# A change to a kernel

A Trainium2 kernel in raw Bass. Each change is traced through the code before it is run; then its result is given, and at the end why.

## The inputs

From the reference program:

~~~python
kernel_name = 'mk_seq_postln_d2_jaxref_r4_341c7e'
~~~

The reference program's inputs, by name, type and shape:

~~~text
L0_attn_x: float32 [4, 512, 512]
L0_attn_qk_w: float32 [512, 512]
L0_attn_vg_w: float32 [1024, 512]
L0_attn_o_w: float32 [512, 512]
L0_attn_a_w: float32 [16, 512]
L0_attn_b_w: float32 [16, 512]
L0_attn_b_bias: float32 [16]
L0_attn_beta_bias: float32 [16]
L0_attn_A_log: float32 [16]
L0_attn_dt_bias: float32 [16]
L0_attn_q_conv_w: float32 [256, 1, 4]
L0_attn_k_conv_w: float32 [256, 1, 4]
L0_attn_v_conv_w: float32 [512, 1, 4]
L0_ffn_gate_weight: float32 [8, 512]
L0_ffn_gate_up_weights: float32 [8, 704, 512]
L0_ffn_down_weights: float32 [8, 512, 352]
L0_ffn_shared_gate_up: float32 [1408, 512]
L0_ffn_shared_down: float32 [512, 704]
L1_attn_in_proj_w: float32 [2048, 512]
L1_attn_conv_w: float32 [1024, 4]
L1_attn_conv_b: float32 [1024]
L1_attn_x_proj_w: float32 [160, 1024]
L1_attn_dt_proj_w: float32 [1024, 128]
L1_attn_dt_proj_b: float32 [1024]
L1_attn_A_log: float32 [1024, 16]
L1_attn_D: float32 [1024]
L1_attn_out_proj_w: float32 [512, 1024]
L1_ffn_W_up: float32 [2048, 512]
L1_ffn_W_gate: float32 [2048, 512]
L1_ffn_W_down: float32 [512, 2048]
~~~

## The kernel

This version passes the check below. Parts that the changes do not touch are left out, as marked.

~~~python
from contextlib import ExitStack
import numpy as np
import concourse.bass as bass
from concourse import mybir
F32 = mybir.dt.float32
F32R = mybir.dt.float32r
BF16 = mybir.dt.bfloat16
U32 = mybir.dt.uint32
ALU = mybir.AluOpType
ACT = mybir.ActivationFunctionType
AX_X = mybir.AxisListType.X
ds = bass.ds
P = 128
B, T, D = 4, 512, 512
KT = D // P
NTOK = B * T
H, DK, DV = 16, 16, 32
CH = 16
NCH = T // CH
HG = 2
TL = HG * B
# ... lines 22 to 28 left out
SC = NC0 - EC
# ... lines 30 to 50 left out
def build(nc, a, out):
    ctx = ExitStack()
    with ctx:
# ... lines 54 to 60 left out
        def rview(at, size, pat=None, **kw):
            nr[0] += 1
            with nc.sbuf_tensor(f"skip{nr[0]}", [P, at], F32), nc.sbuf_tensor(f"r{nr[0]}", [P, size], F32R) as v:
                pass
            v = v[:]
# ... lines 66 to 73 stand in the diff
        hal = [rview(at, 512) for at in (45056, 45568, 38912, 39424)]
        SET_AT = (8192, 25856)
        whi = [rview(at, WALL) for at in SET_AT]
        wlo = [rview(at + WALL, WALL) for at in SET_AT]
        xbh = rview(23296, 1024, "p (u k t) -> p u k t", u=2, k=KT)
        xbl = rview(24320, 1024, "p (u k t) -> p u k t", u=2, k=KT)
        ath = rview(38912, 768, "p (u m) -> p u m", u=2)
        atl = rview(39680, 768, "p (u m) -> p u m", u=2)
        txh = rview(17664, 2048, "p (k t) -> p k t", k=KT)
# ... lines 83 to 89 left out
        ar = sb("arena", [P, 47104])
        def view(at, size, pat=None, **kw):
            v = ar[:, at:at + size]
            return v.rearrange(pat, **kw) if pat else v
        x = view(0, 8192, "p (k t) -> p k t", k=KT)
        KQ = view(0, 8192, "p (s l t) -> p s l t", s=2, l=TL)
        QT = view(8192, 4096, "p (l t) -> p l t", l=TL)
# ... lines 97 to 99 left out
        MT = view(20480, 4096, "p (l t) -> p l t", l=TL)
# ... lines 101 to 106 left out
        EX = 36864
# ... lines 108 to 115 left out
        KX = view(EX, 2048, "p (s l m) -> p s l m", s=2, l=TL)
        QX = view(EX + 2048, 2048, "p (s l m) -> p s l m", s=2, l=TL)
# ... lines 118 to 124 stand in the diff
        rinv = vtok[0:64, 2:4, 256:512]
        def gram_slot(b, n):
            if b == B - 1:
                at = qks[:, n % 4]
            else:
                at = (QT[:, B - 1], QT[:, TL - 1], KQ[:, 0, B - 1], KQ[:, 0, TL - 1])[n % 4]
            return at.rearrange("p (c m) -> p c m", c=4)
        def key_rows(b, i):
            return acc[:, i] if b == B - 1 else KQ[:, 1, i * B + B - 1]
        dec = sb("dec", [P, 4, TL * NCH])
# ... lines 135 to 143 left out
        small = sb("small", [P, 64])
# ... lines 145 to 174 left out
        psum = ctx.enter_context(nc.psum_tensor("psum", [P, 8, 512], F32))
        g_scr = scratch("g_scr", (B, P, 4 * T))
# ... lines 177 to 198 left out
        def wait(eng, name, n):
            eng.wait_ge(s[name], base.get(name, 0) + n)
        for new, old, at in (
                ("vt_mm", "gt_mm", B), ("vnt_ok", "gt_row", B), ("tp_ok", "sq_ok", B), ("s_mm", "nrm_mm", B),
                ("stt_ok", "std_ok", B), ("vd_ok", "rinv_ok", B), ("ab_in2", "xload", 64), ("ab_in3", "wload", 48),
                ("kd_in0", "m_out", 16 * B), ("kd_in1", "v_in", 256), ("dvx", "bc_mm", 4 * B),
                ("xt_mm", "conv_mm", NQKV * B), ("xt_ok", "first_ok", NQKV * B), ("rk_mm", "gt_mm", B + 2 * NCH), ("sl_ok", "gt_row", B + 2 * NCH),
# ... lines 206 to 215 stand in the diff
            renew(new, old, at)
        ring = [("r", 0, 0)]
# ... lines 218 to 226 left out
        def ring_wait(pe, *tile):
# ... lines 228 to 237 left out
            elif kind == "k":
                pe.wait_ge(s["kc_ok"], 2 * b + i + 1)
            else:
                pe.wait_ge(s["g_free"], 2 + 8 * b + (4 if kind == "v" else 0) + i + 1)
        lnsq = tmpA[:]
# ... lines 243 to 254 stand in the diff
        ha = [view(at, 512) for at in (37120, 25344, 44032, 44544)]
        XT = view(8192, 8192, "p (t c) -> p t c", t=NTOK // P)
# ... lines 257 to 260 left out
        ob = view(40448, 2048, "p (u r c) -> p u r c", u=2, r=2)
        G = [view(at, 4096, "p (t i c) -> p t i c", t=4, i=2) for at in (8192, 12288, 8192, 21248)]
        ytk = view(39936, 2048, "p (u c) -> p u c", u=4)
        rt = view(37632, 256)
        r_e4 = view(33536, 128, "p (t e) -> p t e", t=NTOK // P)
        r_top = rt[:, 32:64].rearrange("p (t e) -> p t e", t=4)
        r_ixf = rt[:, 64:96].rearrange("p (t e) -> p t e", t=4)
        r_lg = rt[:, 96:128].rearrange("p (t e) -> p t e", t=4)
        r_sum = rt[:, 128:144]
        NT = NTOK // P
        hot = view(46080, 256, "p (i t e) -> p i t e", i=2, t=NT)
        both = view(46336, 128, "p (t e) -> p t e", t=NT)
# ... lines 273 to 301 left out
        ta = view(12288, 1024, "p (s t) -> p s t", s=2)
# ... lines 303 to 319 stand in the diff
            pe.wait_ge(s["ln_sq"], q + 1)
            for k in range(KT):
                for r, t in zip(rowq, colq):
                    ins = nc.tensor.matmul(psum[r, 7, 0:P], onesd[:, 0:32], lnsq[:, k, t], start=(k == 0), stop=(k == KT - 1))
            ins.then_inc(s["ln_var"], 1)
        def root_rows_act(act, q):
            act.wait_ge(s["ln_var"], q + 1)
            nc.scalar.activation(lnstd[:, 0:P], psum[:, 7, 0:P], ACT.Sqrt, bias=epsc[:, 3:4], scale=1.0 / 256).then_inc(s["ln_std"], 1)
        def inverse_rows_dve(dve, q):
            dve.wait_ge(s["ln_std"], q + 1)
            if q:
                wait(dve, "ln_b", 4 * q)
            nc.vector.reciprocal(lnrs[:, 0:P], lnstd[:, 0:P]).then_inc(s["ln_c2"], 1)
        def spread_rows_pe(pe, q):
            pe.wait_ge(s["ln_c2"], q + 1)
            for n, r in enumerate(rowq):
                if n >= 2:
                    wait(pe, "ln_b", 4 * q + n - 1)
                nc.tensor.matmul(psum[:, 6 + n % 2, colq[n // 2]], onesd[r, :], lnrs[r, 0:P], start=True, stop=True).then_inc(s["ln_b"], 1)
        def apply_rows_dve(dve, q):
            xb = x[:, :, q * T:(q + 1) * T].rearrange("p k (h w t) -> p k h w t", h=2, w=2)
            wait(dve, "ln_b", 4 * q + 4)
            for w in range(2):
                rs = psum[:, 6 + w, 0:2 * P].rearrange("p (h t) -> p h t", h=2).unsqueeze(1).broadcast_to([P, KT, 2, P])
                ins = nc.vector.tensor_tensor(xb[:, :, :, w], xb[:, :, :, w], rs, ALU.mult)
            ins.then_inc(s["ln_done"], 1)
# ... lines 346 to 348 left out
        def square_act(act, q):
            act.wait_ge(s["ln_c"], q + 1)
            nc.scalar.activation(lnsq, x[:, :, (q % B) * T:(q % B + 1) * T], ACT.Square).then_inc(s["ln_sq"], 1)
# ... lines 352 to 357 left out
        def center_dve(dve, q):
            v = nc.vector
            xb = x[:, :, (q % B) * T:(q % B + 1) * T]
            dve.wait_ge(s["ln_mean"], q + 1)
            v.tensor_tensor(xb, xb, psum[:, 7].unsqueeze(1).broadcast_to([P, KT, T]), ALU.subtract).then_inc(s["ln_c"], 1)
# ... lines 363 to 368 left out
        def apply_scale_dve(dve, q):
            xb = x[:, :, (q % B) * T:(q % B + 1) * T]
            dve.wait_ge(s["ln_c2"], q + 1)
            nc.vector.tensor_tensor(xb, xb, lnrs.unsqueeze(1).broadcast_to([P, KT, T]), ALU.mult).then_inc(s["ln_done"], 1)
# ... lines 373 to 375 left out
        def mean_pe(pe, q):
            mm = nc.tensor.matmul
            pe.wait_ge(s["x_ok"], q + 1)
            xb = x[:, :, (q % B) * T:(q % B + 1) * T]
# ... lines 380 to 404 left out
        def moe_sync(sp):
# ... lines 406 to 425 left out
            def tokens(k):
                u = k % 2
                if k >= 2:
                    wait(sp, "bx_mm", 2 * (k - 1))
                sp.dma_start(xr[:, u], x_scr[BLK * k:BLK * k + BLK].rearrange("(r p) c -> p r c", p=P)).then_inc(s[f"xr_in{u}"], 16)
# ... lines 431 to 491 left out
        def scan_sync(sp):
# ... lines 493 to 495 left out
            def load(kind, b, i):
                n = slot_of(kind, b, i)
                sp.wait_ge(s["cw_used"], n + 1)
                src = a["inw"][:, i + 4 * (kind == "z")] if kind != "out" else a["outw"][:, i]
# ... lines 500 to 627 left out
        def moe_act(act):
# ... lines 629 to 645 left out
            def tile_out(t):
                wait(act, "xt_mm", t + 1)
                cp(XT[:, t], psum[:, 7]).then_inc(s["xt_ok"], 1)
            def hi(k, j):
# ... lines 650 to 654 left out
                if k >= 2 and j in (0, 2):
                    wait(act, ("bu_mm", None, "bd_mm")[j], 2 * (k - 1))
# ... lines 657 to 668 left out
            def act_hi(h):
                wait(act, "bt_mm", h + 1)
                if h >= 2:
                    wait(act, "bd_mm", h - 1)
                cp(ath[:, h % 2], psum[:, 7, 0:384]).then_inc(s["bah_ok"], 1)
            def rows_out(h):
                k = h // 2
                wait(act, "bd_mm", h + 1)
# ... lines 677 to 679 left out
            def scale_rows(i):
# ... lines 681 to 683 left out
                    wait(act, "ct_mm", i - 3)
                for w, o in ((0, ytk[:, t]), (1, G[b][:, t, 1])):
# ... lines 686 to 699 stand in the diff
            for h in range(NH):
                nx = h // 2 + 1
# ... lines 702 to 716 left out
            for n in range(NA, NS2):
                silu(n)
                round_h(n)
                b, part = norm_of(n)
# ... lines 721 to 728 left out
        def scan_act(act):
            act.sem_inc(s["dt_ok"], 2)
# ... lines 731 to 881 left out
            for t, part in (("dn", 0), ("gu", 2), ("gu", 3), ("dn", 1)):
                to, name, done = (tdn, "dn1", "td_in") if t == "dn" else (tgu, "gu1", "tg_in")
                act.dma_start(to[part].rearrange("p c m -> p (c m)" if t == "dn" else "p c w m -> p (c w m)"),
                              a[name][:, 4096 * part:4096 * part + 4096]).then_inc(s[f"{done}{part}"], 16)
        def weight_part_sync(sp, k):
            w, h = divmod(k // 2, 4)
            if w < 2:
# ... lines 889 to 900 stand in the diff
            def silu(n):
# ... lines 902 to 907 left out
            def round_h(n):
                act.wait_ge(s["t_act"], n + 3)
                act.wait_ge(s["t_dn"], n + 1)
                nc.scalar.copy(tah[n % 4], ta[:, n % 2]).then_inc(s["th_ok"], 1)
            def round_x(b, i):
                k = slice(2 * i, 2 * i + 2)
                nc.scalar.copy(txh[:, k], x[:, k, b * T:(b + 1) * T]).then_inc(s["xh_ok"], 1)
            act.wait_ge(s["z_ok"], NDT * B)
            act.wait_ge(s["ln_done"], 2 * B + 1)
# ... lines 917 to 938 left out
            for i in range(2):
                half = slice(256 * i, 256 * i + 256)
                act.wait_ge(s["ln_c"], q + 1 + i)
                nc.scalar.activation(lnsq[:, :, half], x[:, :, q % B * T + 256 * i:q % B * T + 256 * i + 256], ACT.Square).then_inc(s["ln_sq"], 1)
            for i in range(2):
                half = slice(256 * i, 256 * i + 256)
                act.wait_ge(s["ln_var"], q + 1 + i)
                nc.scalar.activation(lnstd[:, half], psum[:, 7 - i, 0:256], ACT.Sqrt, bias=epsc[:, 1:2]).then_inc(s["ln_std"], 1)
        def route_dve(dve, b, ch):
            v = nc.vector
            tb = slice(4 * b, 4 * b + 4)
            dve.wait_ge(s["lg_mm"], b + 1)
            ch.link(v.tensor_copy(r_lg, psum[:, 6, 0:32].rearrange("p (t e) -> p t e", t=4)))
            for t in range(4):
                ch.link(v.max(r_top[:, t], r_lg[:, t]))
                ch.link(v.max_index(r_ix[:, t], r_top[:, t], r_lg[:, t]))
            v.tensor_tensor(r_e4[:, tb], r_top, r_top[:, :, 0:1].broadcast_to([P, 4, E]), ALU.subtract).then_inc(s["rt_d"], 1)
            ch.link(v.tensor_copy(r_ixf, r_ix[:]))
            io = iota8.unsqueeze(1).broadcast_to([P, 4, E])
            for i in range(2):
                ch.link(v.tensor_tensor(hot[:, i, tb], r_ixf[:, :, i:i + 1].broadcast_to([P, 4, E]), io, ALU.is_equal))
            v.tensor_tensor(both[:, tb], hot[:, 0, tb], hot[:, 1, tb], ALU.add).then_inc(s["mk_ok"], 1)
        def route_weights_dve(dve, ch):
            v = nc.vector
            dve.wait_ge(s["rt_a"], 1)
            ch.link(v.tensor_reduce(r_sum, r_e4, AX_X, ALU.add))
            ch.link(v.reciprocal(wtop[:, 0], r_sum))
            ch.link(v.tensor_tensor(wtop[:, 1], r_e4[:, :, 1], wtop[:, 0], ALU.mult))
        def slots_dve(dve, ch):
# ... lines 968 to 989 left out
            ch.link(v.tensor_tensor(own, hot, tot_t.unsqueeze(1).broadcast_to([P, 2, NT, E]), ALU.mult))
            slotf = cum.rearrange(flat)[:, 0:2 * NT]
            ch.link(v.tensor_reduce(slotf.rearrange("p (i t) -> p i t", i=2), own, AX_X, ALU.add))
# ... lines 993 to 996 left out
            ch.link(v.tensor_reduce(eidf, past, AX_X, ALU.add))
# ... lines 998 to 1006 stand in the diff
                u = n % 4
                dve.wait_ge(s[f"f_gin{u}"], 16 * (n // 4 + 1))
                if n >= 2:
                    dve.wait_ge(s["f_u"], n - 1)
                v.tensor_copy(guh[pair(n)], gu[slot(n)]).then_inc(s["f_gh"], 1)
                dve.wait_ge(s["f_gh"], n + 1)
                v.tensor_tensor(gul[pair(n)], gu[slot(n)], guh[pair(n)].bitcast(F32), ALU.subtract).then_inc(s["f_gs"], 1)
# ... lines 1014 to 1032 left out
            def rest_x(b):
                dve.wait_ge(s["xh_ok"], b + 1)
                v.tensor_tensor(xl[b], x[:, :, b * T:(b + 1) * T], xh[b].bitcast(F32), ALU.subtract).then_inc(s["xl_ok"], 1)
            def add_shared(b):
                xb = x[:, :, b * T:(b + 1) * T]
# ... lines 1038 to 1040 left out
                v.tensor_tensor(xb, xb, psum[:, 0:4], ALU.add).then_inc(s["sx_ok" if b < B - 1 else "x_ok"], 1)
# ... lines 1042 to 1053 left out
            def act_lo(h):
                wait(dve, "bah_ok", h + 1)
                if h >= 2:
                    wait(dve, "bd_mm", h - 1)
                v.tensor_tensor(atl[:, h % 2], psum[:, 7, 0:384], ath[:, h % 2].bitcast(F32), ALU.subtract).then_inc(s["bal_ok"], 1)
            def act_b(h):
                wait(dve, "bs_ok", h + 1)
                wait(dve, "bu_mm", h + 1)
                if h >= 2:
                    wait(dve, "bt_mm", h - 1)
                v.tensor_tensor(hact[:, h % 2, 0:FE], hsil[:, h % 2], psum[:, U_BANK[h % 2], 0:FE], ALU.mult).then_inc(s["ba_ok"], 1)
            def add_routed(i):
# ... lines 1066 to 1069 left out
                wait(dve, "ct_mm", i + 1)
                last = t == 3 and b < B - 1
# ... lines 1072 to 1092 stand in the diff
                    add_shared(0)
                for j in {NA - 3: (0,), NA - 2: (1,), NA - 1: (2, 3)}.get(n, ()):
# ... lines 1095 to 1111 left out
            for n in range(NA, NS2):
# ... lines 1113 to 1124 left out
                b, part = norm_of(n)
# ... lines 1126 to 1132 left out
        def residual_dve(dve, q):
            xb = x[:, :, (q % B) * T:(q % B + 1) * T]
            dve.wait_ge(s["y_mm"], q + 1)
            nc.vector.tensor_tensor(xb, xb, psum[:, 0:4], ALU.add).then_inc(s["x_ok"], 1)
            dve.wait_ge(s["x_ok"], q + 1)
            ln_dve(dve, q)
        def residual_tile(dve, b, m):
            xb = x[:, m, b * T:(b + 1) * T]
# ... lines 1141 to 1256 left out
        def ternary_dve(dve):
# ... lines 1258 to 1280 left out
            def residual(b):
                q = 3 * B + b
                xb = x[:, :, b * T:(b + 1) * T]
# ... lines 1284 to 1322 left out
            for m in range(KT):
                xb = x[:, m, q % B * T:q % B * T + T]
# ... lines 1325 to 1327 left out
            for i in range(2):
                xb = x[:, :, q % B * T + 256 * i:q % B * T + 256 * i + 256]
                dve.wait_ge(s["ln_mean"], q + 1 + i)
                v.tensor_tensor(xb, xb, psum[:, 7 - i, 0:256].unsqueeze(1).broadcast_to([P, KT, 256]), ALU.subtract).then_inc(s["ln_c"], 1)
            for i in range(2):
                xb, half = x[:, :, q % B * T + 256 * i:q % B * T + 256 * i + 256], slice(256 * i, 256 * i + 256)
# ... lines 1334 to 1336 left out
                v.tensor_tensor(xb, xb, lnrs[:, half].unsqueeze(1).broadcast_to([P, KT, 256]), ALU.mult).then_inc(s["ln_done"], 1)
        def logits_pe(pe, b):
            pe.wait_ge(s["ln_done"], b + 1)
            if b:
                pe.wait_ge(s["rt_d"], b)
            for t in range(4):
                for k in range(KT):
                    ins = nc.tensor.matmul(psum[:, 6, t * E:(t + 1) * E], x[:, k, b * T + t * P:b * T + (t + 1) * P], gw[:, k],
                                           start=(k == 0), stop=(k == KT - 1))
            ins.then_inc(s["lg_mm"], 1)
        G_BANK, U_BANK = (4, 0), (5, 1)
        NA = 2 * SC
# ... lines 1349 to 1361 left out
        def moe_pe(pe):
# ... lines 1363 to 1399 left out
            def tile_in(t):
                if t >= NT:
                    return
                if t == 0:
                    pe.wait_ge(s["ln_done"], B)
                else:
                    wait(pe, "xt_ok", t)
                for k in range(KT):
                    ins = tr(psum[:, 7, k * P:(k + 1) * P], x[:, k, t * P:(t + 1) * P], ident)
                ins.then_inc(s["xt_mm"], 1)
# ... lines 1410 to 1447 left out
            def act_t(h):
# ... lines 1449 to 1451 left out
                else:
                    wait(pe, "pad_ok", 1)
                    wait(pe, "xt_ok", NT)
                for j in range(3):
                    ins = tr(psum[:, 7, j * P:(j + 1) * P], hact[:, h % 2, j * P:(j + 1) * P], ident)
                ins.then_inc(s["bt_mm"], 1)
            def down_b(h):
                u = h // 2 % 2
                wait(pe, "bal_ok", h + 1)
# ... lines 1461 to 1471 left out
                ins.then_inc(s["bd_mm"], 1)
            def combine_t(i):
# ... lines 1474 to 1477 left out
                if t == 0 and b:
                    pe.wait_ge(s["x_ok"], B + b)
                for k in range(KT):
                    ins = tr(psum[:, 6, k * P:(k + 1) * P], ytk[:, t, k * P:(k + 1) * P], ident)
# ... lines 1482 to 1503 stand in the diff
                if h:
# ... lines 1505 to 1512 left out
            for n in range(NA, NS2):
                b, part = norm_of(n)
# ... lines 1515 to 1528 left out
            pe.sem_inc(s["y_mm"], B)
# ... lines 1530 to 1729 left out
        def _(sp):
# ... lines 1731 to 1767 left out
            for b in range(B):
# ... lines 1769 to 1782 left out
                sp.dma_start(g_scr[b], gst.rearrange("p c t -> p (c t)")).then_inc(s["g_out"], 16)
# ... lines 1784 to 1801 left out
            sp.wait_ge(s["k_out"], 32 * B)
# ... lines 1803 to 1817 stand in the diff
            scan_sync(sp)
# ... lines 1819 to 1821 left out
        def _(pool):
# ... lines 1823 to 1826 left out
            nc.gpsimd.memset(onesd[:], 1.0 / D).then_inc(s["ini"], 1)
# ... lines 1828 to 1832 left out
            def expand(dst, src, i, done):
                l = dst.shape[1]
                nc.gpsimd.tensor_tensor(dst.rearrange("p l (h j) -> p l h j", h=8),
                                        src[:, :, ds(i * CH, CH)].unsqueeze(2).broadcast_to([P, l, 8, CH]),
                                        bmask.unsqueeze(1).unsqueeze(3).broadcast_to([P, l, 8, CH]),
                                        ALU.mult).then_inc(done, 1)
            for n in range(16 * B):
# ... lines 1840 to 1843 left out
                if n >= 4:
                    pool.wait_ge(s["g1_mm"], n - 3)
                nc.gpsimd.tensor_tensor(gram_slot(b, n).rearrange("p c (h j) -> p c h j", h=8),
                                        KQ[:, 0, l, t:t + 64].rearrange("p (c j) -> p c j", c=4).unsqueeze(2).broadcast_to([P, 4, 8, CH]),
                                        bmask.unsqueeze(1).unsqueeze(3).broadcast_to([P, 4, 8, CH]),
                                        ALU.mult).then_inc(s["kx_ok"], 1)
            pool.wait_ge(s["g1_mm"], 16 * B)
            pool.wait_ge(s["qs_ok"], NQKV * B)
            pool.wait_ge(s["t_out"], 128 * (B - 1))
# ... lines 1853 to 1866 stand in the diff
            wait(pool, "hs_ok", 1)
# ... lines 1868 to 1871 left out
            g.tensor_scalar(hsel, hsel, 0.0, 1.0 / DV, ALU.is_equal, ALU.mult).then_inc(s["hs_ok"], 1)
            g.tensor_scalar(hselT, hselT, 0.0, None, ALU.is_equal).then_inc(s["hs_ok"], 1)
# ... lines 1874 to 1878 left out
        def _(act):
            ch = Chain(act, s["ach"])
            act.wait_ge(s["ini"], 4)
            act.sem_inc(s["o_ok"], 2)
            act.wait_ge(s["consts"], 16)
            act.sem_inc(s["g_free"], 2)
# ... lines 1885 to 1888 left out
            def keys_copy(b, i):
                act.wait_ge(s["kc_mm"], 2 * b + i + 1)
                if b and b < B - 1:
                    act.wait_ge(s["k_out"], 32 * b)
                nc.scalar.copy(key_rows(b, i), psum[:, ring_bank("k", b, i)]).then_inc(s["kc_ok"], 1)
# ... lines 1894 to 1942 left out
            def chain_a(x, y, q=None, n=0):
                if x:
                    hg, i, u = x
                    act.wait_ge(s["ks_mm"], 2 * i + hg + 1)
                    nc.scalar.copy(kst[:, hg], psum[:, 6, 0:P]).then_inc(s["kst_ok"], 1)
                if y:
# ... lines 1949 to 1953 left out
                    nc.scalar.copy(stt[:, g], psum[:, 6, P:2 * P]).then_inc(s["stt_ok"], 1)
                if q is not None:
                    weight_sum_act(act, q, n)
                if x:
                    act.wait_ge(s["tr_mm"], 4 + 2 * i + hg + 1)
                    nc.scalar.copy(vnt[:, hg], psum[:, hg, 0:P]).then_inc(s["vnt_ok"], 1)
                if y:
                    act.wait_ge(s["o_mm"], 4 + 2 * k + g + 1)
# ... lines 1962 to 1970 stand in the diff
                u = i % 2
                chain_a((1, i, u), (0, i, u))
                chain_a((0, i + 1, 1 - u), (1, i, u))
            chain_a((1, NCH - 1, 1), (0, NCH - 1, 1))
            chain_a(None, (1, NCH - 1, 1))
            def o_square(b):
                if b:
                    act.wait_ge(s["ms_mm"], b)
                for j in range(KT):
                    wait(act, "o_re", 4 * b + j + 1)
                    nc.scalar.activation(osq[:, j], psum[:, 4 + j % 2], ACT.Square).then_inc(s["osq_ok"], 1)
            def o_root(b):
                if b:
                    wait(act, "ob_mm", b)
                act.wait_ge(s["ms_mm"], b + 1)
                nc.scalar.activation(ostd, psum[:, 4, 0:P], ACT.Sqrt, bias=epsc[:, 2:3]).then_inc(s["ostd_ok"], 1)
# ... lines 1987 to 2003 stand in the diff
        @block.vector
        def _(dve):
# ... lines 2006 to 2009 left out
            dve.sem_inc(s["conv_ok"], 2)
            dve.sem_inc(s["tl_ok"], 2)
            dve.sem_inc(s["bc_used"], 4)
            dve.sem_inc(s["ab_used"], 2)
            c3 = "p (c i) -> p c i"
            def gram_evict(b, k):
                n, l, at = 4 * b + k, k // 2 * B + b, slice(256 * (k % 2), 256 * (k % 2) + 256)
                dve.wait_ge(s["g1_mm"], 4 * n + 4)
                g = psum[:, n % 2].rearrange("p (c w i) -> p c w i", w=2, i=CH)
                v.tensor_tensor(MT[:, l, at].rearrange(c3, i=CH), g[:, :, 0], LTB[:, l, at].rearrange(c3, i=CH), ALU.mult)
                v.tensor_tensor(AT[:, l, at].rearrange(c3, i=CH), g[:, :, 1], LT[:, l, at].rearrange(c3, i=CH), ALU.mult
                                ).then_inc(s["g_ev"], 1)
# ... lines 2022 to 2036 left out
                    dve.sem_inc(s["pt_ok"], 1)
# ... lines 2038 to 2134 left out
            dve.wait_ge(s["t_in"], 16 * B)
            dve.wait_ge(s["g_free"], 2 + 8 * B)
            dve.wait_ge(s["kc_ok"], 2 * B)
            gcp = psum[:, 7, 0:TL * NCH].rearrange("p (l c) -> p l c", l=TL)
            bmp = psum[:, 7, TL * NCH:TL * NCH + 8]
            ch.link(v.tensor_copy(gcp, gC))
            ch.link(v.tensor_copy(bmp, bmask))
            def expand(dst, src, i, done):
                v.tensor_tensor(dst.rearrange("p l (h j) -> p l h j", h=8),
                                src[:, :, ds(i * CH, CH)].unsqueeze(2).broadcast_to([P, B, 8, CH]),
                                bmp.unsqueeze(1).unsqueeze(3).broadcast_to([P, B, 8, CH]), ALU.mult).then_inc(done, 1)
# ... lines 2146 to 2152 stand in the diff
                    ly = slice(g * B, g * B + B)
                    wait(dve, "vt_mm", 2 * k + g + 1)
                    v.tensor_tensor(Vd[:, ly], psum[:, 4 + g, P:2 * P].rearrange("p (l v) -> p l v", l=B),
                                    dcol[:, ly, ds(k, 1)].broadcast_to([P, B, DV]), ALU.mult).then_inc(s["vd_ok"], 1)
                if x:
                    hg, i, u = x
                    lx = slice(hg * B, hg * B + B)
                    dve.wait_ge(s["kst_mm"], 2 * i + hg + 1)
                    v.tensor_tensor(R[:, lx], psum[:, 4 + hg, 0:P].rearrange("p (l v) -> p l v", l=B),
                                    nbg[:, lx, ds(i, 1)].broadcast_to([P, B, DV]), ALU.mult).then_inc(s["r_ok"], 1)
                    dve.wait_ge(s["o_mm"], 4 + 2 * i + hg - 1)
                    expand(AX_[:, lx], AT[:, lx], i, s["ax_ok"])
                if y:
                    wait(dve, "dvx", 2 * k + g + 1)
                    wait(dve, "s_mm", 2 * k + g + 1)
                    v.tensor_tensor(S[:, 1 - w, ly], S[:, 1 - w, ly], psum[:, 4 + g, 2 * P:3 * P].rearrange("p (l v) -> p l v", l=B),
                                    ALU.add).then_inc(s["s_ok"], 1)
                    if more:
# ... lines 2171 to 2179 stand in the diff
                    i = 2 * half + u
                    chain_v((1, i, u), (0, i, u))
                    chain_v((0, i + 1, 1 - u), (1, i, u))
            i = NCH - 2
            chain_v((1, i, 0), (0, i, 0))
            chain_v((0, i + 1, 1), (1, i, 0))
            chain_v((1, i + 1, 1), (0, i + 1, 1), more=False)
            chain_v(None, (1, i + 1, 1), more=False)
            def times_gate(b):
                u = b % 2
                dve.wait_ge(s[f"ol_in{u}"], 16 * (b // 2 + 1))
                if b >= 2:
# ... lines 2192 to 2198 stand in the diff
            def times_inverse(b):
                dve.wait_ge(s["og_ok"], 4 * b + 4)
                wait(dve, "ob_mm", b + 1)
                for q, t in enumerate(colq):
                    o = ot[:, b % 2, :, t]
                    v.tensor_tensor(o, o, psum[:, q].rearrange("p (j t) -> p j t", j=KT), ALU.mult).then_inc(s["on2"], 1)
            scales_dve(dve, ch)
# ... lines 2206 to 2225 stand in the diff
        @block.tensor
        def _(pe):
# ... lines 2228 to 2230 left out
            pe.sem_inc(s["o_mm"], 4)
            pe.sem_inc(s["tr_mm"], 4)
            pe.sem_inc(s["cw_used"], 2)
            pe.sem_inc(s["red_mm"], 4)
            pe.sem_inc(s["t_dn"], 4)
            def keys_t(b, i):
# ... lines 2237 to 2240 left out
                ins.then_inc(s["kc_mm"], 1)
            def gram_group(b, k):
                n, l = 4 * b + k, k // 2 * B + b
                if n >= 2:
                    pe.wait_ge(s["g_ev"], n - 1)
                for j in range(4):
# ... lines 2247 to 2250 left out
                    ins.then_inc(s["g1_mm"], 1)
            for b in range(B):
                pe.wait_ge(s["xload"], 64)
                xb = xin[:, :, b * T:(b + 1) * T]
# ... lines 2255 to 2258 left out
                def gate_rows(b):
                    xb = xin[:, :, b * T:(b + 1) * T]
# ... lines 2261 to 2325 left out
            pe.wait_ge(s["g_ev"], 4 * B)
            pe.wait_ge(s["pt_ok"], B)
# ... lines 2328 to 2330 left out
            def chain_t(x, y):
# ... lines 2332 to 2338 stand in the diff
                        mm(tr[q], V[:, l, i], TX[:, u, l], start=True, stop=False)
                    pe.wait_ge(s["kx2_ok"], i + 1)
                    pe.wait_ge(s["s_ok"], 2 + 2 * i + hg - 1)
                    for l, q in heads(hg):
                        ins = mm(psum[q, 6, 0:P], S[:, u, l], KX[:, u, l], start=True, stop=True)
                    ins.then_inc(s["ks_mm"], 1)
# ... lines 2345 to 2348 left out
                if x:
                    pe.wait_ge(s["qx_ok"], i + 1)
# ... lines 2351 to 2354 left out
                    nc.tensor.transpose(psum[:, 4 + hg, 0:P], kst[:, hg], ident).then_inc(s["kst_mm"], 1)
                if y:
# ... lines 2357 to 2362 left out
                    pe.wait_ge(s["ax_ok"], 2 * k + g + 1)
# ... lines 2364 to 2382 left out
            def values_back(b, j):
# ... lines 2384 to 2392 left out
                ins.then_inc(s["o_re"], 1)
            def mean_squares(b):
                pe.wait_ge(s["osq_ok"], 4 * b + 4)
                pe.wait_ge(s["og_ok"], 4 * b + 3)
# ... lines 2397 to 2400 left out
            def spread_roots(b):
# ... lines 2402 to 2405 left out
                ins.then_inc(s["ob_mm"], 1)
            pe.wait_ge(s["o_ok"], 2 + 2 * NCH)
            pe.wait_ge(s["s_ok"], 2 + 2 * NCH)
            pe.wait_ge(s["ab_ok"], 48)
            mm(psum[:, 7, 0:48], onesd[:], small[:, 16:64], start=True, stop=True).then_inc(s["sum_mm"], 1)
            for j in range(KT):
                values_back(0, j)
            wait(pe, "hs_ok", 3)
# ... lines 2414 to 2416 left out
            for b in range(B):
                pe.wait_ge(s["on2"], 4 * (b + 1))
                if b:
                    pe.wait_ge(s["x_ok"], b)
# ... lines 2421 to 2440 stand in the diff
def kernel(**inp):
# ... lines 2442 to 2477 left out
        np.eye(P, dtype=f), selk, selkT, bones, delta, smask, bmask, dl16, iota8, convw, hp,
# ... lines 2479 to 2528 left out
~~~

## The check

Each version is built for the chip and then run in the instruction-level simulator with its race detector on. The run must end, and the outputs must be finite and agree with the reference within bounds. A version can fail by a data race, a semaphore race, a deadlock, NaN or inf, wrong values, a read of memory that it has not written, or a refusal by the build. The simulator fills memory that was never written with NaN and refuses most reads of bytes that still belong to an earlier tile.

## Change 1, to the kernel above

~~~diff
--- before.py
+++ after.py
@@ -66,8 +66,8 @@
             return v.rearrange(pat, **kw) if pat else v
         xh = [rview(at, 2048, "p (k t) -> p k t", k=KT) for at in (21248, 32000, 25856, 16896)]
         xl = [rview(at, 2048, "p (k t) -> p k t", k=KT) for at in (23296, 34048, 27904, 18944)]
-        guh = [rview(at, 2 * D) for at in (37888, 38912, 33024, 34048)]
-        gul = [rview(at, 2 * D) for at in (39936, 40960, 35072, 36096)]
+        guh = [rview(at, 2 * D) for at in (37888, 39936, 33024, 34048)]
+        gul = [rview(at, 2 * D) for at in (38912, 40960, 35072, 36096)]
         dnh = [rview(at, D) for at in (41984, 42496, 37120, 37632)]
         dnl = [rview(at, D) for at in (43008, 43520, 38144, 42496)]
         hah = [rview(at, 512) for at in (44032, 44544, 45056, 45568)]
@@ -118,7 +118,7 @@
         TX = view(EX + 4096, 2048, "p (s l m) -> p s l m", s=2, l=TL)
         AX_ = view(EX + 6144, 1024, "p (l m) -> p l m", l=TL)
         KDX = view(EX + 7168, 2048, "p (s l m) -> p s l m", s=2, l=TL)
-        absw = [view(4096 + 1024 * i, 1024, "p (c m) -> p c m", c=2) for i in range(4)]
+        absw = [view(at, 1024, "p (c m) -> p c m", c=2) for at in (4096, 5120, 46080)]
         tmpA = sb("tmpA", [P, 4, 512])
         ptmp = tmpA[:, 0:2].rearrange("p a t -> p (a t)")
         std = vtok[0:64, 0:2, 256:512]
@@ -206,10 +206,10 @@
                 ("rk_ini", "sq_ok", B + NCH), ("sh_mm", "nrm_mm", B + 2 * NCH), ("sx_ok", "std_ok", B + 2 * NCH), ("wh_ok", "rinv_ok", B + 2 * NCH),
                 ("wl_ok", "bc_mm", 4 * B + 2 * NCH), ("bx_mm", "g_mm", 8 * B), ("bxh_ok", "ab_mm", 2 * B), ("bxl_ok", "gt_a", 2 * B),
                 ("bg_mm", "gt_d", 2 * B), ("bu_mm", "qs_ok", NQKV * B), ("bs_ok", "kx_ok", 16 * B), ("ba_ok", "kx2_ok", NCH),
-                ("bt_mm", "qx_ok", NCH), ("bah_ok", "tx_ok", NCH), ("bal_ok", "ax_ok", 2 * NCH), ("bd_mm", "ks_mm", 2 * NCH),
+                ("bt_mm", "qx_ok", NCH), ("bah_ok", "tx_ok", 0), ("bal_ok", "ax_ok", 2 * NCH), ("bd_mm", "ks_mm", 2 * NCH),
                 ("bo_ok", "r_ok", 2 * NCH), ("cm_a", "tr_mm", 4 + 2 * NCH), ("cm_ok", "vn_ok", 2 * NCH), ("pad_ok", "st_mm", 2 * NCH), ("ct_mm", "kst_ok", 2 * NCH),
                 ("cx_ok", "kst_mm", 2 * NCH),
-                ("o_re", "g_ev", 4 * B), ("ob_mm", "g1_mm", 16 * B), ("ln_b", "pt_ok", B), ("hs_ok", "kc_ok", 2 * B),
+                ("pm_ok", "kc_ok", 2 * B), ("o_re", "g_ev", 4 * B), ("ob_mm", "g1_mm", 16 * B), ("ln_b", "pt_ok", B), ("hs_ok", "kc_mm", 2 * B),
                 ("w_in0", "m_in", 128 * B), ("w_in1", "t_out", 128 * B), ("xr_in0", "xload", 64 + 96),
                 ("xr_in1", "wload", 48 + 96), ("tg_in0", "ab_in0", 96), ("tg_in1", "ab_in1", 96), ("tg_in2", "v_in1", 128),
                 ("tg_in3", "o_out0", 16), ("td_in0", "o_out1", 16), ("td_in1", "o_out2", 16), ("oo_out0", "g_out", 64), ("oo_out1", "vt_out", 64)):
@@ -243,12 +243,12 @@
         lnstd = dec[:, 0:2].rearrange("p a t -> p (a t)")
         lnrs = dec[:, 2:4].rearrange("p a t -> p (a t)")
         ot = view(37888, 4096, "p (s k t) -> p s k t", s=2, k=KT)
-        gl = view(41984, 4096, "p (s k t) -> p s k t", s=2, k=KT)
+        gl = [view(at, 2048, "p (k t) -> p k t", k=KT) for at in (6144, 41984, 44032, 41984)]
         osq = view(34560, 2048, "p (k t) -> p k t", k=KT)
         ostd = view(32000, P)
         hsel = view(32128, 128, "p (j i) -> p j i", j=KT)
         hselT = view(32256, 512, "p (j m) -> p j m", j=KT)
-        wo = view(23808, 2048, "p (k m) -> p k m", k=KT)
+        wo = view(8192, 2048, "p (k m) -> p k m", k=KT)
         gu = [view(at, 2 * D) for at in (25856, 26880, 27904, 28928, 29952, 30976)]
         dn = [view(at, D) for at in (29952, 30464, 30976, 31488, 32000, 32512)]
         hs = [view(at, 512) for at in (36096, 36608, 43008, 43520)]
@@ -303,17 +303,19 @@
         bc_scr = scratch("bc_scr", (B, 2 * NS, T))
         def attn_post_sync(sp):
             def gates(b):
-                if b >= 2:
-                    sp.wait_ge(s["og_ok"], 4 * (b - 1))
-                sp.dma_start(gl[:, b % 2].rearrange("p k t -> p (k t)"), g_scr[b]).then_inc(s[f"ol_in{b % 2}"], 16)
+                sp.dma_start(gl[b].rearrange("p k t -> p (k t)"), g_scr[b]).then_inc(s[f"ol_in{b % 2}"], 16)
             def tokens(b):
                 sp.dma_start(x[:, :, b * T:(b + 1) * T], a["x"][:, :, b * T:(b + 1) * T]).then_inc(s[f"o_out{b}"], 16)
-            gates(0)
             sp.dma_start(wo, a["wo"]).then_inc(s["xl_in"], 16)
-            for b in range(B):
-                if b:
-                    gates(b)
-                tokens(b)
+            gates(1)
+            sp.wait_ge(s["og_ok"], 4)
+            tokens(0)
+            gates(2)
+            tokens(1)
+            sp.wait_ge(s["og_ok"], 8)
+            gates(3)
+            tokens(2)
+            tokens(3)
         rowq = [slice(32 * q, 32 * q + 32) for q in range(4)]
         colq = [slice(P * q, P * q + P) for q in range(4)]
         def var_rows_pe(pe, q):
@@ -686,14 +688,19 @@
                     nc.scalar.activation(o, G[b][:, t, w], ACT.Identity, scale=wtop[:, w, i:i + 1]).then_inc(s["cm_a"], 1)
             for n in range(NA):
                 silu(n)
-                for t in (3 * n, 3 * n + 1):
-                    if t < NT:
+                if n == 0:
+                    root_rows_act(act, B - 1)
+                for t in (3 * n - 6, 3 * n - 5):
+                    if 0 <= t < NT:
                         tile_out(t)
                 round_h(n)
-                if 3 * n + 2 < NT:
-                    tile_out(3 * n + 2)
+                if 0 <= 3 * n - 4 < NT:
+                    tile_out(3 * n - 4)
                 if n == 2:
                     round_x(1)
+                if n == 3:
+                    act.wait_ge(s["rt_d"], B)
+                    nc.scalar.activation(r_e4, r_e4, ACT.Exp).then_inc(s["rt_a"], 1)
                 for j in {NA - 3: (0,), NA - 2: (1,), NA - 1: (2, 3)}.get(n, ()):
                     hi(0, j)
             tokens_hi(0)
@@ -889,12 +896,12 @@
                 src = a["gu1"].rearrange("p (h c w m) -> p h w c m", h=4, c=4, w=2)[:, h, w]
             else:
                 src = a["dn1"][:, 2048 * h:2048 * h + 2048].rearrange("p (c m) -> p c m", c=4)
-            sp.dma_start(absw[k % 4], src[:, 2 * (k % 2):2 * (k % 2) + 2]).then_inc(s[f"ab_in{k % 4}"], 16)
+            sp.dma_start(absw[k % 3], src[:, 2 * (k % 2):2 * (k % 2) + 2]).then_inc(s[f"ab_in{k % 4}"], 16)
         def weight_sum_act(act, q, n):
             k = n // 2
-            wait(act, f"ab_in{k}", 16 * q + 16)
-            part = absw[k][:, n % 2]
-            nc.scalar.activation(part, part, ACT.Abs, accum_out=small[:, ds(8 * q + n + 16, 1)]).then_inc(s["ab_ok"], 1)
+            wait(act, f"ab_in{k % 4}", 48 * q + 16 * (k // 4) + 16)
+            part = absw[k % 3][:, n % 2]
+            nc.scalar.activation(part, part, ACT.Abs, accum_out=small[:, ds(24 * q + n + 16, 1)]).then_inc(s["ab_ok"], 1)
         def ternary_act(act):
             act.sem_inc(s["t_s"], 1)
             act.sem_inc(s["t_up"], 1)
@@ -998,9 +1005,11 @@
             ch.link(v.tensor_scalar(eidf, eidf, float(E - 1), None, ALU.min))
             v.tensor_copy(eid_i[:], eidf).then_inc(s["sl_ok"], 1)
         def residual_only(dve, q):
-            xb = x[:, :, (q % B) * T:(q % B + 1) * T]
-            dve.wait_ge(s["y_mm"], q + 1)
-            nc.vector.tensor_tensor(xb, xb, psum[:, 0:4], ALU.add).then_inc(s["x_ok"], 1)
+            for m in range(KT):
+                xb = x[:, m, q * T:(q + 1) * T]
+                wait(dve, "pm_ok", 4 * q + m + 1)
+                ins = nc.vector.tensor_tensor(xb, xb, psum[:, m], ALU.add)
+            ins.then_inc(s["x_ok"], 1)
         def moe_dve(dve, ch):
             v = nc.vector
             def split_gu(n):
@@ -1072,21 +1081,27 @@
                 v.tensor_tensor(xt, xt, psum[:, 6].rearrange("p (k m) -> p k m", k=KT), ALU.add).then_inc(s["x_ok"] if last else s["cx_ok"], 1)
             rest_x(0)
             split_gu(0)
-            inverse_rows_dve(dve, B - 1)
             split_dn(0)
-            apply_rows_dve(dve, B - 1)
-            split_gu(1)
-            route_dve(dve, B - 1, ch)
-            route_weights_dve(dve, ch)
+            residual_only(dve, B - 1)
+            route_dve(dve, B - 2, ch)
+            center_dve(dve, B - 1)
             for n in range(NA):
-                if 0 < n < NA - 1:
+                if n + 1 < NA:
                     split_gu(n + 1)
                 gate_times_up(n)
+                if n == 0:
+                    inverse_rows_dve(dve, B - 1)
+                if n == 1:
+                    route_dve(dve, B - 1, ch)
                 if n + 1 < NA:
                     split_dn(n + 1)
                 rest(n)
                 if n == 0:
+                    apply_rows_dve(dve, B - 1)
+                if n == 2:
                     slots_dve(dve, ch)
+                if n == 5:
+                    route_weights_dve(dve, ch)
                 if n == 3:
                     rest_x(1)
                 if n == SC:
@@ -1482,22 +1497,25 @@
                 ins.then_inc(s["ct_mm"], 1)
             for n in range(NA):
                 gate_or_up(n, 0)
-                if n == 0:
+                if n == 1:
                     spread_rows_pe(pe, B - 1)
-                else:
-                    tile_in(3 * n)
-                if n == 1:
+                if n >= 2:
+                    tile_in(3 * n - 6)
+                if n == 2:
                     ranks()
                 gate_or_up(n, 1)
                 if n == 0:
+                    var_rows_pe(pe, B - 1)
+                if n == 1:
                     logits_pe(pe, B - 1)
-                    tile_in(0)
-                tile_in(3 * n + 1)
+                if n >= 2:
+                    tile_in(3 * n - 5)
                 if n == NA - 1:
                     tokens_t(0)
                 if n:
                     down(n - 1)
-                tile_in(3 * n + 2)
+                if n >= 2:
+                    tile_in(3 * n - 4)
             down(NA - 1)
             for h in range(NH):
                 gate_or_up_b(h, 0)
@@ -1803,15 +1821,16 @@
             sp.wait_ge(s["ini"], 9)
             for i in range(2):
                 keys_in(i)
-            for k in range(3):
+            for k in range(2):
                 weight_part_sync(sp, k)
             for i in range(2, NCH):
                 sp.wait_ge(s["st_mm"], 2 * i - 2)
                 keys_in(i)
-                if i + 1 < 24:
+                if i < 24:
                     if i >= 3:
                         sp.wait_ge(s["ab_ok"], 2 * (i - 2))
-                    weight_part_sync(sp, i + 1)
+                    weight_part_sync(sp, i)
+            sp.dma_start(gl[0].rearrange("p k t -> p (k t)"), g_scr[0]).then_inc(s["ol_in0"], 16)
             sp.wait_ge(s["o_ok"], 2 + 2 * NCH)
             attn_post_sync(sp)
             moe_sync(sp)
@@ -1853,14 +1872,21 @@
             pool.wait_ge(s["ab_mm"], 2 * B)
             nc.gpsimd.memset(KDX, 0.0).then_inc(s["ini"], 1)
             pool.wait_ge(s["k_out"], 32 * B)
-            with pool.Fori(0, NCH // 2) as half:
+            for i in range(2):
+                expand(KX[:, i], KQ[:, 0], i, s["kx2_ok"])
+                expand(QX[:, i], QT, i, s["qx_ok"])
+            pool.wait_ge(s["t_in"], 16 * B)
+            for i in range(2):
+                expand(TX[:, i], MT, i, s["tp_ok"])
+            with pool.Fori(1, NCH // 2) as half:
                 for u in range(2):
                     i = 2 * half + u
+                    pool.wait_ge(s["ks_mm"], 2 * i - 2)
+                    expand(KX[:, u], KQ[:, 0], i, s["kx2_ok"])
+                    pool.wait_ge(s["kst_mm"], 2 * i - 2)
+                    expand(QX[:, u], QT, i, s["qx_ok"])
                     pool.wait_ge(s["tr_mm"], 2 * i + 2)
-                    expand(KX[:, u], KQ[:, 0], i, s["kx2_ok"])
-                    expand(QX[:, u], QT, i, s["qx_ok"])
-                    pool.wait_ge(s["t_in"], 16 * B)
-                    expand(TX[:, u, B:], MT[:, B:], i, s["tp_ok"])
+                    expand(TX[:, u], MT, i, s["tp_ok"])
             pool.wait_ge(s["o_ok"], 2 + 2 * NCH)
             g = nc.gpsimd
             g.memset(epsc[:, 3:4], EPS_LN / 256).then_inc(s["hs_ok"], 1)
@@ -1962,9 +1988,9 @@
                     nc.scalar.copy(O[:, g, :, ds(k * CH, CH)],
                                    psum[:, 2 + g, 0:P].rearrange("p (h i) -> p h i", h=8)).then_inc(s["o_ok"], 1)
             chain_a((0, 0, 0), None)
-            with act.Fori(0, 6) as q:
-                for r in range(4):
-                    i, u = 4 * q + r, r % 2
+            with act.Fori(0, 2) as q:
+                for r in range(12):
+                    i, u = 12 * q + r, r % 2
                     chain_a((1, i, u), (0, i, u), q, 2 * r)
                     chain_a((0, i + 1, 1 - u), (1, i, u), q, 2 * r + 1)
             for i in range(24, NCH - 1):
@@ -1987,17 +2013,14 @@
             o_square(0)
             o_root(0)
             wait(act, "hs_ok", 1)
-            for b in range(B):
-                if b + 1 < B:
-                    o_square(b + 1)
-                    o_root(b + 1)
-                else:
-                    act.wait_ge(s["ln_done"], 1)
-                    nc.scalar.copy(xh[0], x[:, :, 0:T]).then_inc(s["xh_ok"], 1)
+            for b in range(B - 1):
+                o_square(b + 1)
+                o_root(b + 1)
                 square_act(act, b)
                 root_rows_act(act, b)
-            act.wait_ge(s["rt_d"], B)
-            nc.scalar.activation(r_e4, r_e4, ACT.Exp).then_inc(s["rt_a"], 1)
+            act.wait_ge(s["ln_done"], 1)
+            nc.scalar.copy(xh[0], x[:, :, 0:T]).then_inc(s["xh_ok"], 1)
+            square_act(act, B - 1)
             moe_act(act)
             scan_act(act)
             ternary_act(act)
@@ -2146,7 +2169,6 @@
             for hg in range(HG):
                 v.memset(S[:, 0, hg * B:hg * B + B], 0.0).then_inc(s["s_ok"], 1)
                 v.memset(S[:, 1, hg * B:hg * B + B], 0.0).then_inc(s["dvx"], 1)
-            expand(TX[:, 0, 0:B], MT[:, 0:B], 0, s["tx_ok"])
             def chain_v(x, y, more=True):
                 if y:
                     g, k, w = y
@@ -2171,9 +2193,6 @@
                         dve.wait_ge(s["s_ok"], 2 + 2 * k + g + 1)
                         v.tensor_tensor(S[:, w, ly], S[:, 1 - w, ly], gcp[:, ly, ds(k + 1, 1)].broadcast_to([P, B, DV]),
                                         ALU.mult).then_inc(s["dvx"], 1)
-                if x and hg == 1 and more:
-                    dve.wait_ge(s["tr_mm"], 4 + 2 * i - 1)
-                    expand(TX[:, 1 - u, 0:B], MT[:, 0:B], i + 1, s["tx_ok"])
             chain_v((0, 0, 0), None)
             with dve.Fori(0, NCH // 2 - 1) as half:
                 for u in range(2):
@@ -2192,7 +2211,7 @@
                     dve.wait_ge(s["y_mm"], b - 1)
                 for j in range(KT):
                     dve.wait_ge(s["osq_ok"], 4 * b + j + 1)
-                    v.tensor_tensor(ot[:, u, j], psum[:, 4 + j % 2], gl[:, u, j], ALU.mult).then_inc(s["og_ok"], 1)
+                    v.tensor_tensor(ot[:, u, j], psum[:, 4 + j % 2], gl[b][:, j], ALU.mult).then_inc(s["og_ok"], 1)
             def inverse_root(b):
                 dve.wait_ge(s["ostd_ok"], b + 1)
                 v.reciprocal(ostd, ostd).then_inc(s["orv"], 1)
@@ -2206,20 +2225,18 @@
             times_gate(0)
             inverse_root(0)
             times_inverse(0)
-            for b in range(B):
-                if b + 1 < B:
-                    times_gate(b + 1)
+            for b in range(B - 1):
+                times_gate(b + 1)
                 dve.wait_ge(s[f"o_out{b}"], 16)
                 residual_only(dve, b)
-                if b + 1 < B:
-                    inverse_root(b + 1)
+                inverse_root(b + 1)
+                center_dve(dve, b)
+                times_inverse(b + 1)
                 if b:
                     route_dve(dve, b - 1, ch)
-                center_dve(dve, b)
-                if b + 1 < B:
-                    times_inverse(b + 1)
-                    inverse_rows_dve(dve, b)
-                    apply_rows_dve(dve, b)
+                inverse_rows_dve(dve, b)
+                apply_rows_dve(dve, b)
+            dve.wait_ge(s[f"o_out{B - 1}"], 16)
             moe_dve(dve, ch)
             scan_dve(dve)
             ternary_dve(dve)
@@ -2332,7 +2349,7 @@
                 if x:
                     hg, i, u = x
                     tr = psum[:, hg, 0:P]
-                    wait(pe, ("tx_ok", "tp_ok")[hg], i + 1)
+                    wait(pe, "tp_ok", i + 1)
                     if i:
                         wait(pe, "vnt_ok", 2 * i + hg - 1)
                     for l, q in heads(hg):
@@ -2421,20 +2438,23 @@
                 for m in range(KT):
                     for k in range(KT):
                         ins = mm(psum[:, m], wo[:, k, m * P:(m + 1) * P], ot[:, b % 2, k], start=(k == 0), stop=(k == KT - 1))
+                    ins.then_inc(s["pm_ok"], 1)
                     if m == 0 and b:
                         spread_rows_pe(pe, b - 1)
                     if m in (1, 2) and b + 1 < B:
                         values_back(b + 1, 2 * m - 2)
                         values_back(b + 1, 2 * m - 1)
-                ins.then_inc(s["y_mm"], 1)
+                pe.sem_inc(s["y_mm"], 1)
                 if b + 1 < B:
                     mean_squares(b + 1)
-                if b:
+                else:
                     logits_pe(pe, b - 1)
                 mean_pe(pe, b)
                 if b + 1 < B:
                     spread_roots(b + 1)
-                var_rows_pe(pe, b)
+                    if b:
+                        logits_pe(pe, b - 1)
+                    var_rows_pe(pe, b)
             moe_pe(pe)
             scan_pe(pe)
             ternary_pe(pe)
~~~

### Trace

1. Hunks in order, facts only.
- guh/gul[0..1] addresses are interleaved.
- absw shrinks to three slots: 4096, 5120, 46080.
- `bah_ok` takes `tx_ok` at 0. `pm_ok` takes `kc_ok`, and `hs_ok` moves to `kc_mm`.
- gl becomes four views, and wo moves to 8192.
- attn_post_sync is reordered.
- moe_act: root_rows_act enters at n=0, tile_out is delayed, and Exp of `r_e4` moves to n==3.
- Weight sums rotate modulo 3 in a 2x12 loop.
- residual_only goes per bank on `pm_ok`.
- moe_dve: route_dve(B-1), inverse, apply and route_weights move into the n loop, slots moves from n==0 to n==2, and center now stands just ahead of the loop.
- moe_pe: spread, var, logits, ranks and tile_in are shifted.
- The key loop in sync loads part i, then gl[0].
- Pool takes over all TX expansion, and DVE loses it.
- The attention tails of ACT, DVE and PE are rearranged. `y_mm` now comes from `pe.sem_inc`.

2. guh/gul. `ot` slot 0 is 37888..39936 and slot 1 is 39936..41984. split_gu(0) writes 37888..39936, which is slot 0, last read by projection 2. DVE has passed residual_only(2), which waits for `pm_ok` 12. split_gu(1) writes slot 1 after residual_only(3) waited for `pm_ok` 16. Both closed.

3. absw rotation. Part k goes to absw[k % 3] on ab_in{k % 4}. ACT reads global part 12q+k. For q=1, n=10: k=5, part 17, slot 17%3=2=5%3, semaphore 17%4=1=5%4, count 48+16+16=80=16*(17//4+1). The column is 24+10+16=50, and the last is 24+23+16=63, inside 64. At i=3 sync waits for `ab_ok` 2, so part 0 is finished before part 3 lands in slot 0. At i=23 it waits for 42, so parts 0..20 are done. Each semaphore ends at 96, as the renew table needs. Other owners of 46080 during the scan are in omitted lines; KDX ends at 44032+2048=46080.

4. gl and tokens. gl[0] at 6144..8192 is x[:, 3]. tokens(0) follows `og_ok` 4, which times_gate(0) produces after reading gl[0]. gl[3] reuses gl[1] after `og_ok` 8. gl[2] reuses ol_in0 only after the first load was consumed. times_gate(1) needs only gates(1), which is issued before any og wait, so there is no cycle. wo at 8192 follows the last `o_ok`, when QT is spent. XT overwrites wo only after transposes that PE issues behind projection 3, and the Trainium skill states that matmuls complete in program order.

5. Does `pe.sem_inc(s["y_mm"], 1)` fire too early? The PSUM page of the Trainium skill warns that a sequencer increment is not a completion signal. times_gate(b+1) rewrites the `ot` slot that projection b-1 read. DVE has already passed residual_only(b-1), which waited for matmul-attached `pm_ok` 4b. The slot is safe without relying on `y_mm`.

6. Pool TX expansion. Chunk 0 and 1 are written up front. For i=2, `tr_mm` 6 with its seed of 4 means the two groups of chunk 0 are done, freeing TX slot 0. KX waits `ks_mm` 2 and QX waits `kst_mm` 2. kst_mm is issued behind the QX wait on PE; the exact QX readers are partly omitted. tp_ok receives 32 increments, matching `("rk_ini", "sq_ok", B + NCH)`.

7. Lifetime of `r_e4`, whose consumers moved. It is `view(33536, 128)`, words 33536..33664. Before the change, Exp and route_weights_dve finished ahead of the n loop. Now route_dve(B-1) writes it at n==1, ACT exponentiates it at n==3, and DVE reduces it at n==5. What else is written there meanwhile? xh[1] is `rview(32000, 2048)`, words 32000..34048, which contains all of `r_e4`. rview reserves a skip of `at` words, and the passing layout treats these offsets as arena offsets.

8. ACT runs `if n == 2: round_x(1)`, the rounding that fills xh[1], on the DVE side matched by `rest_x(1)` at n==3. The body of moe_act's round_x is omitted, but rest_x(b) waits for `xh_ok` b+1 and reads `xh[b]`, so this call must have filled xh[1]. round_x(1) therefore overwrites `r_e4` before Exp.

9. Ordering against readers. On DVE at n==3 the order is split_gu(4), gate_times_up(3), split_dn(4), rest(3), rest_x(1). On ACT at n==3 it is silu(3), tile_outs, round_h(3), a tile_out, `act.wait_ge(s["rt_d"], B)`, Exp in place on `r_e4`. `rt_d` reached B at DVE's n==1. The ACT side's visible needs reach at most DVE's gate product for n=3, not rest_x(1). rest_x(1) waits for `xh_ok` 2, given at ACT's n==2, and not for `rt_a`. So ACT writes 33536..33664 while DVE may read xh[1] over the same words, with no semaphore either way. `rt_a` is first awaited at n==5, after rest_x(1), and this orders the Exp only before later work.

10. Is round_x(1) itself unordered with route_dve(B-1)? round_h(2) precedes it and consumes DVE's n=2 product, issued after route_dve at n==1, so that overwrite seems ordered and only destroys values. The softmax inputs become x values and part of xh[1] becomes exponentials, so numbers would be wrong as well.

11. Other moves: slots_dve at n==2 uses hot at 46080 and up, after route_dve at n==1. absw[2] there is long spent. ln row steps keep the order var, root, inverse, spread, apply: PE var at n=0, ACT root at n=0, DVE inverse at n=0, PE spread at n=1, DVE apply at n=0. Does DVE apply at n=0 block PE gate_or_up(1, 0)? split_gu(1) comes earlier on DVE, so PE reaches spread.

12. Weighing: the moved Exp extends `r_e4` across the life of xh[1]. The unordered ACT write against DVE's read of xh[1] exists on every schedule, and the race detector should name it before outputs are compared. Wrong values are the second consequence. The forecast is a data race.

Verdict before the run: it fails with a data race (chance of passing: 7 in 100).

### Result

The version read memory that it had not written, or went out of bounds.

~~~text
RuntimeError: Attempt to read data for sbuf tensor arena (id: 118) accessed memory that's potentially conflicting with
  - r2 (line 63, 
~~~

## Trying a fix

Steps 7 and 8 found this fault. The message, cut after line 63, names r2, the second `rview`, `xh[1]` at 32000..34048. The conflicting `arena` read is likely Exp on `r_e4` at 33536. The last read of `r_e4` must precede `round_x(1)`.

~~~diff
--- before.py
+++ after.py
@@ -698,8 +698,8 @@
                     tile_out(3 * n - 4)
                 if n == 2:
-                    round_x(1)
-                if n == 3:
                     act.wait_ge(s["rt_d"], B)
                     nc.scalar.activation(r_e4, r_e4, ACT.Exp).then_inc(s["rt_a"], 1)
+                if n == 3:
+                    round_x(1)
                 for j in {NA - 3: (0,), NA - 2: (1,), NA - 1: (2, 3)}.get(n, ()):
                     hi(0, j)
@@ -1101,5 +1101,5 @@
                 if n == 2:
                     slots_dve(dve, ch)
-                if n == 5:
+                if n == 2:
                     route_weights_dve(dve, ch)
                 if n == 3:
~~~

Exp runs at n == 2 and the linked weight reduction follows on DVE at n == 2. `round_x(1)` at n == 3 likely comes after the DVE product of n == 3 through `round_h(3)`, so `r_e4` is dead by then. `rest_x(1)` still finds its rounding ahead of it on ACT. Remaining risks are a wait cycle in left-out bodies and a second fault among the moved tiles, temporaries or semaphores. Chance of passing: 66 in 100.

The patched version passed the check.

The run confirms that ending every use of `r_e4` before `xh[1]` is filled removes the refusal; the patched version was not run on a chip. The patch cures the fault. It gives up part of the change: `route_weights_dve` moves from `n == 5` to `n == 2`, Exp moves from `n == 3` to `n == 2`, and `round_x(1)` starts one trip later. That `round_h(3)` orders it was a guess at left-out lines, which the pass supports. Neither hunk was tested alone.

## Why change 1 failed

The deciding rule is the check's own, printed above: most reads are refused when their bytes still belong to an earlier tile, here `xh[1]`. `xh[1]` is a tensor of its own, and Exp reads `r_e4` through `arena`. It is the likely reader, since the other two printed reads of `r_e4`, both in `route_weights_dve`, come after its wait for `rt_a`.

Before the change, Exp stood ahead of `moe_act` and `route_weights_dve` ahead of the DVE loop.

On a chip. It would be harmed: by the code's addresses, Exp would take rounded x values as logit differences, and its result would damage `xh[1]`. Not run.

The trace in hindsight. Steps 7, 8 and 10 reached the cause. The false step is 12, which ranked the Exp write against `rest_x(1)` first and treated the overwrite only as wrong values. Exp is in place, so it reads `r_e4` before it can write, and `round_x(1)` precedes it in the same ACT stream. The conflicting read is therefore fixed by program order. The printed check and the separate tensor made by `rview` pointed to a refused read, not to a data race.

Step 9 is sound that `rest_x(1)` waits only for `xh_ok` and that no printed wait orders Exp against it, but step 12's "exists on every schedule" describes missing order, not what is met first. No run shows that race. In the patched version Exp comes before `round_x(1)` on ACT, and `rest_x(1)` waits for that rounding, so the race is gone.

To carry over. When a buffer's consumers are moved later in a kernel with overlaid views, compare its address range with every tensor or view filled in the new interval. If the filled one is a separate tensor and the first late access, ordered behind the fill, reads (an in-place activation does), expect the refusal of that read, since the check refuses most such reads, unless a race is met first. Two views of one tensor, such as two views of `arena`, have the same owner, so an overlap between them has to be found as a race or as wrong values.
